# A change to a kernel

A Trainium2 kernel in raw Bass. Each change is traced through the code before it is run; then its result is given, and at the end why.

## The inputs

From the reference program:

~~~python
kernel_name = 'mk_seq_preln_d2_jaxref_r8_cf7c97'
~~~

The reference program's inputs, by name, type and shape:

~~~text
L0_attn_hidden_states: float32 [1, 1024, 512]
L0_attn_in_proj_w: float32 [10304, 512]
L0_attn_conv_weight: float32 [6144, 4]
L0_attn_conv_bias: float32 [6144]
L0_attn_dt_bias: float32 [64]
L0_attn_A_log: float32 [64]
L0_attn_D: float32 [64]
L0_attn_norm_weight: float32 [4096]
L0_attn_out_proj_w: float32 [512, 4096]
L0_ffn_gate_qweight: int32 [64, 1376]
L0_ffn_gate_scales: float32 [4, 1376]
L0_ffn_gate_qzeros: int32 [4, 172]
L0_ffn_gate_g_idx: int32 [512]
L0_ffn_up_qweight: int32 [64, 1376]
L0_ffn_up_scales: float32 [4, 1376]
L0_ffn_up_qzeros: int32 [4, 172]
L0_ffn_up_g_idx: int32 [512]
L0_ffn_down_qweight: int32 [172, 512]
L0_ffn_down_scales: float32 [10, 512]
L0_ffn_down_qzeros: int32 [10, 64]
L0_ffn_down_g_idx: int32 [1376]
L1_attn_Wq: float32 [512, 16, 32]
L1_attn_bq: float32 [16, 32]
L1_attn_Wk: float32 [512, 16, 8]
L1_attn_bk: float32 [16, 8]
L1_attn_Wv: float32 [512, 16, 8]
L1_attn_bv: float32 [16, 8]
L1_ffn_W_base: float32 [512, 512]
L1_ffn_b_base: float32 [512]
L1_ffn_W_router: float32 [8, 512]
L1_ffn_A: float32 [8, 16, 512]
L1_ffn_B: float32 [8, 512, 16]
~~~

## The kernel

This version passes the check below. Parts that the changes do not touch are left out, as marked.

~~~python
from contextlib import ExitStack
import numpy as np
import concourse.bass as bass
from concourse import mybir
F32 = mybir.dt.float32
F32R = mybir.dt.float32r
BF16 = mybir.dt.bfloat16
I32 = mybir.dt.int32
U32 = mybir.dt.uint32
ALU = mybir.AluOpType
ACT = mybir.ActivationFunctionType
AX = mybir.AxisListType
P = 128
L = 1024
D = 512
KT = D // P
HALF = L // 2
NC = L // P
CH = NC // 2
H = 64
HD = 64
G = 8
HG = H // G
GW = HG * HD
NS = 128
TAPS = 4
# ... lines 27 to 32 stand in the diff
NTHR = 63
KD = PART + PART * HG + NTHR
MASK = -32768.0
def wait(eng, sem, count):
    if isinstance(count, int) and count <= 0:
        return
    eng.wait_ge(sem, count)
def at(eng, value):
    return value if isinstance(value, int) else eng.snap(value)
def three_pass(pe, out, lhs, rhs, k_tiles):
    last = None
    for k in range(k_tiles):
        (lh, ll), (rh, rl) = lhs(k), rhs(k)
        for n, (a, b) in enumerate(((lh, rh), (lh, rl), (ll, rh))):
            last = pe.matmul(out, a, b, start=(k == 0 and n == 0), stop=(k == k_tiles - 1 and n == 2))
    return last
def mixer(nc, io, ctx, x_res, ident):
    def sb(name, shape, dt=F32):
        return ctx.enter_context(nc.sbuf_tensor(name, shape, dt))
    def pb(name):
        return ctx.enter_context(nc.psum_tensor(name, [P, 512], F32))
    def sem(name):
# ... lines 55 to 61 stand in the diff
    norm_w = sb("norm_scale", [P, G, GW // P])
    pre = sb("pre", [P, 2, HALF + TAPS - 1])
    halo = sb("halo", [P, TILES, TAPS - 1])
    conv = sb("conv", [P, 2, HALF])
    conv_th = sb("conv_th", [P, 2, HALF])
    xbc = sb("xbc", [P, TILES, L])
    d_lhs = sb("decay_lhs", [KD, 2, P], BF16)
    d_rhs = sb("decay_rhs", [KD, 2, HG * P], BF16)
    em = sb("em", [P, 2, HG * P])
    gm = sb("gm", [P, P])
    b_tok = sb("b_tok", [P, P])
    xs = sb("xs", [P, 2, GW])
    x_dt = sb("x_dt", [P, GW])
    x_w = sb("x_w", [P, GW])
    x_d = sb("x_d", [P, GW])
    y = sb("y", [P, 2, GW])
    gate_th = sb("gate_th", [P, GW])
    gate = sb("gate", [P, GW])
    z = sb("z", [P, GW])
    zt_hi = sb("zt_hi", [P, GW // P, P], F32R)
    zt_lo = sb("zt_lo", [P, GW // P, P], F32R)
    junk = sb("junk", [P, GW])
    state = sb("state", [P, GW])
    state_dec = sb("state_dec", [P, GW])
    dt_t = sb("dt_t", [P, NC, H])
    dtw_t = sb("dtw_t", [P, NC, H])
    ecum_t = sb("ecum_t", [P, NC, H])
    etot_t = sb("etot_t", [P, NC, H])
    head_g = sb("head_g", [P, 4, NC, HG])
    d_g = sb("d_g", [P, HG])
    tri = sb("tri_mask", [P, P])
    d_b = sb("d_b", [P, H])
    head_c = sb("head_consts", [P, 4])
    stats = sb("stats", [P, NC, 6])
    mean_var = sb("mean_var", [P, NC, 2])
    rstd = sb("rstd", [P, NC])
    m_half = sb("m_half", [P, 1])
    ss = sb("ss", [P, 2])
    ssv = sb("ssv", [P, 2])
    g_rstd = sb("g_rstd", [P, 2])
    xnt = xs
    p_tile, p_gate, p_d0, p_d1 = pb("p_tile"), pb("p_gate"), pb("p_d0"), pb("p_d1")
    p_x, p_in, p_y, p_gb = pb("p_x"), pb("p_in"), pb("p_y"), pb("p_gb")
    parts = nc.dram_tensor("cum_parts", [G, PART, HG, L], BF16, kind="Internal").ap()
    w_rows = io["w"].rearrange("n p c -> (n p) c")
# ... lines 107 to 118 stand in the diff
        sem(f"act_{k}") for k in ("xs", "e", "cin", "th", "tg", "zhi", "ss", "whi"))
    s_head = sem("ve_head")
    s_gm, s_m, s_halo, s_tap, s_xc, s_sg, s_zlo, s_res, s_t, s_y, s_z, s_stu, s_v, s_wloo = (
        sem(f"ve_{k}") for k in ("gm", "m", "halo", "tap", "xc", "sg", "zlo", "res", "t", "y", "z",
                                 "stu", "v", "wloo"))
    s_xdt, s_xw, s_xd, s_std, s_txd, s_rs, s_wlo = (
        sem(f"pool_{k}") for k in ("xdt", "xw", "xd", "std", "txd", "rs", "wlo"))
    MADE_IN = [(0, 1), (2, 3), (4,), (5,)]
    SPLIT_IN = {1: (0, 1), 2: (2, 3), 3: (4,), 4: (5,), 7: (6, 7, 8, 9)}
    LAST = NC * G - 1
    def half_cols(hf):
        return slice(hf * HALF, (hf + 1) * HALF)
    def conv_tiles(g, last, c):
        def made(c):
            if last and c >= CH:
                return []
            half = 2 * g + c // CH + 1
            return [(half * TILES + j, g + c // CH, j, 1 - c // CH) for j in MADE_IN[c % CH]]
        return (made(c - 1)[1:] if c % CH else []), made(c)
    def heads(k, c):
        return head_g[:, k, c, :].unsqueeze(2).broadcast_to([P, HG, HD])
# ... lines 140 to 157 stand in the diff
        for c in range(NC):
            sp.dma_start(x_res[:, c, :], io["x"][c * P:(c + 1) * P, :]).then_inc(s_x[c], 16)
            if c == 1:
                sp.dma_start(ident[:], io["ident"]).then_inc(s_const, 16)
                sp.dma_start(head_c[:, 0:2], io["head_c"]).then_inc(s_const, 16)
                sp.dma_start(z[:], io["w_dt"]).then_inc(s_const, 16)
        sp.dma_start(conv_w[:], io["conv_w"]).then_inc(s_const, 16)
        sp.dma_start(norm_w[:], io["norm_w"]).then_inc(s_const, 16)
        sp.dma_start(tri[:], io["tri"]).then_inc(s_const, 16)
        sp.dma_start(d_b[:], io["d"].broadcast_to([P, H])).then_inc(s_const, 16)
        for i in range(2):
            sp.dma_start(d_lhs[:, i, :], io["d_lhs"]).then_inc(s_dconst, 16)
# ... lines 170 to 183 stand in the diff
            wait(sp, s_d, n - 1)
            cs = slice(c * P, (c + 1) * P)
            sp.dma_start(d_lhs[PART:PART + PART * HG, c % 2, :],
                         parts.rearrange("g k h t -> (g k h) t")[bass.ds(lhs_row, PART * HG), cs])\
                .then_inc(s_dl[c % 2], 16)
            sp.dma_start(d_rhs[0:PART, c % 2, :].rearrange("k (h t) -> k h t", h=HG),
                         parts.rearrange("g k h t -> (g k) h t")[bass.ds(rhs_row, PART), :, cs])\
# ... lines 191 to 202 stand in the diff
        def group(g, last):
            for c in range(NC):
                if c + 2 < NC:
                    load_d(g, c + 2)
# ... lines 207 to 213 stand in the diff
                load_w(g, w)
        out_weights(0)
        group(0, False)
        with sp.Fori(1, G - 1) as g:
            out_weights(g)
            group(g, False)
        out_weights(G - 1)
        group(G - 1, True)
    @block.gpsimd
    def _(pool):
        def group(g, last):
            for c in range(NC):
                n = g * NC + c
                st = g * (NC - 1) + c
                if c > 0:
                    pool.wait_ge(s_stu, n)
                    pool.tensor_tensor(by_head(state_dec[:]), by_head(state[:]), heads(ETOT, c), ALU.mult)\
# ... lines 231 to 238 left out
                pool.tensor_tensor(by_head(x_dt[:]), by_head(xs[:, c % 2, :]), heads(DT, c), ALU.mult)\
# ... lines 240 to 243 left out
                pool.tensor_tensor(by_head(x_d[:]), by_head(xs[:, c % 2, :]),
                                   d_g[:].unsqueeze(2).broadcast_to([P, HG, HD]), ALU.mult)\
                    .then_inc(s_xd, 1)
                splits = () if last else SPLIT_IN.get(c, ())
                for w in splits[:2]:
                    w_rest(g + 1, w)
                if c > 0:
                    pool.wait_ge(s_t, st)
                    pool.wait_ge(s_xd, n + 1)
                    pool.tensor_tensor(y[:, c % 2, :], y[:, c % 2, :], x_d[:], ALU.add).then_inc(s_txd, 1)
                for w in splits[2:]:
                    w_rest(g + 1, w)
        def norm(m, slot):
            pool.wait_ge(s_v, m + 1)
            pool.tensor_tensor(g_rstd[:, slot:slot + 1], ssv[:, slot:slot + 1], m_half[:], ALU.pow).then_inc(s_rs, 1)
# ... lines 259 to 275 stand in the diff
        group(G - 1, True)
        norm(LAST, (NC - 1) % 2)
    @block.scalar
# ... lines 279 to 297 stand in the diff
            act.activation(conv_th[:, j % 2, :], conv[:, j % 2, :], ACT.Tanh).then_inc(s_th, 1)
        def z_round(m):
            act.wait_ge(s_zt, m + 1)
            act.activation(zt_hi[:].rearrange("p k t -> p (k t)"), p_in[:], ACT.Copy).then_inc(s_zhi, 1)
        def gate_tanh(m):
            act.wait_ge(s_gate, m + 1)
            wait(act, s_sg, m)
            act.activation(gate_th[:], p_gate[:], ACT.Tanh, scale=0.5).then_inc(s_tg, 1)
        def group(g, last):
            for c in range(NC):
                n = g * NC + c
                first = isinstance(g, int) and n == 0
                left, made = conv_tiles(g, last, c)
                splits = () if last else SPLIT_IN.get(c, ())
                for T, tg, j, _ in left:
                    tile_in(T, tg, j)
                act.wait_ge(s_xt, n + 1)
                wait(act, s_xd, n - 1)
                act.activation(xs[:, c % 2, :], p_x[:], ACT.Copy).then_inc(s_xs, 1)
                if not first:
# ... lines 318 to 320 left out
                for k, p in enumerate((p_d0, p_d1)):
                    act.activation(em[:, c % 2, k * 512:(k + 1) * 512], p[:], ACT.Exp).then_inc(s_e, 1)
# ... lines 323 to 328 left out
                for T, tg, j, _ in made[:1]:
                    tile_in(T, tg, j)
                    if not left:
                        tile_tanh(T, j)
                if c == 0:
                    wait(act, s_out, n)
                    w_round(g, TILES + KT)
                    w_round(g, TILES + KT + 1)
                for w in splits[2:]:
                    w_round(g + 1, w)
                act.wait_ge(s_y, n + 1)
                wait(act, s_ss, n)
                wait(act, s_v, n - 1)
                act.activation(junk[:], y[:, c % 2, :], ACT.Square, accum_out=ss[:, c % 2:c % 2 + 1])\
                    .then_inc(s_ss, 1)
                if left:
                    for T, tg, j, _ in made[:1]:
                        tile_tanh(T, j)
                if not (last and c == NC - 1):
                    gate_tanh(n + 1)
# ... lines 349 to 382 stand in the diff
            group(g, False)
        group(G - 1, True)
        z_round(LAST)
    @block.vector
    def _(ve):
        def first_taps(T, g, j, hf):
            s = j % 2
            wait(ve, s_tap, TAPS * (T - 1))
            if hf == 0:
                ve.memset(pre[:, s, 0:TAPS - 1], 0.0).then_inc(s_halo, 1)
            else:
                ve.tensor_copy(pre[:, s, 0:TAPS - 1], halo[:, j, :]).then_inc(s_halo, 1)
            ve.wait_ge(s_cin, 2 * (T + 1))
            ve.wait_ge(s_halo, T + 1)
            for k in range(TAPS - 2):
                tap(T, g, j, k)
        def tap(T, g, j, k):
            s = j % 2
            wait(ve, s_tap, TAPS * T + k)
            ve.scalar_tensor_tensor(out=conv[:, s, :], in0=pre[:, s, k:k + HALF],
                                    scalar=conv_w[:, bass.ds(g, 1), j, k],
                                    in1=conv[:, s, :], op0=ALU.mult, op1=ALU.add).then_inc(s_tap, 1)
        def last_tap(T, g, j, hf):
            tap(T, g, j, TAPS - 2)
            ve.tensor_copy(halo[:, j, :], pre[:, j % 2, HALF:HALF + TAPS - 1]).then_inc(s_tap, 1)
        def silu(T, g, j, hf):
            ve.wait_ge(s_th, T + 1)
            ve.scalar_tensor_tensor(out=xbc[:, j, half_cols(hf)], in0=conv_th[:, j % 2, :], scalar=1.0,
                                    in1=conv[:, j % 2, :], op0=ALU.add, op1=ALU.mult).then_inc(s_xc, 1)
        def variance(m, slot):
            ve.wait_ge(s_ss, m + 1)
            wait(ve, s_rs, m - 1)
            ve.tensor_scalar(ssv[:, slot:slot + 1], ss[:, slot:slot + 1], 1.0 / GW, EPS, ALU.mult, ALU.add)\
                .then_inc(s_v, 1)
        def z_rest(m):
            ve.wait_ge(s_zhi, m + 1)
            ve.tensor_tensor(zt_lo[:].rearrange("p k t -> p (k t)"), p_in[:],
                             zt_hi[:].rearrange("p k t -> p (k t)").bitcast(F32), ALU.subtract).then_inc(s_zlo, 1)
        def residual(m, c):
            ve.wait_ge(s_out, m + 1)
            ve.wait_ge(s_rs, m + 1)
            wait(ve, s_res, m)
            ve.scalar_tensor_tensor(out=x_res[:, c, :], in0=p_y[:], scalar=g_rstd[:, c % 2:c % 2 + 1],
                                    in1=x_res[:, c, :], op0=ALU.mult, op1=ALU.add).then_inc(s_res, 1)
        def gate_silu(m):
            ve.wait_ge(s_tg, m + 1)
            wait(ve, s_z, m)
            ve.scalar_tensor_tensor(out=gate[:], in0=gate_th[:], scalar=1.0, in1=p_gate[:],
                                    op0=ALU.add, op1=ALU.mult).then_inc(s_sg, 1)
# ... lines 432 to 438 stand in the diff
            wait(ve, s_xd, g * NC)
            wait(ve, s_t, g * (NC - 1))
            for k, a in enumerate((dt_t, dtw_t, ecum_t, etot_t)):
                ve.tensor_scalar(head_g[:, k, :, :], a[:, :, bass.ds(g * HG, HG)], 1.0, None, ALU.mult)\
                    .then_inc(s_head, 1)
            ve.tensor_scalar(d_g[:], d_b[:, bass.ds(g * HG, HG)], 1.0, None, ALU.mult).then_inc(s_head, 1)
            for c in range(NC):
                n = g * NC + c
                st = g * (NC - 1) + c
                first = isinstance(g, int) and n == 0
                left, made = conv_tiles(g, last, c)
                made = made[:1]
                if not first:
# ... lines 452 to 455 left out
                ve.tensor_tensor(gm[:], p_gb[:, 0:P], tri[:], ALU.mult).then_inc(s_gm, 1)
                ve.tensor_copy(b_tok[:], p_gb[:, P:2 * P]).then_inc(s_gm, 1)
                if not first:
# ... lines 459 to 487 left out
                if c > 0:
                    ve.wait_ge(s_std, st)
                    ve.tensor_tensor(state[:], p_x[:], state_dec[:], ALU.add).then_inc(s_stu, 1)
# ... lines 491 to 501 left out
                if c > 0:
                    ve.wait_ge(s_txd, st)
                    ve.tensor_tensor(y[:, c % 2, :], y[:, c % 2, :], p_y[:], ALU.add).then_inc(s_y, 1)
                else:
# ... lines 506 to 508 left out
                    ve.tensor_tensor(y[:, c % 2, :], x_d[:], p_y[:], ALU.add).then_inc(s_y, 1)
                ve.wait_ge(s_y, n + 1)
                ve.wait_ge(s_sg, n + 1)
                wait(ve, s_zt, n)
                ve.tensor_tensor(z[:], y[:, c % 2, :], gate[:], ALU.mult).then_inc(s_z, 1)
                if left:
                    for tile in made:
                        last_tap(*tile)
                        silu(*tile)
                if not (last and c == NC - 1):
                    gate_silu(n + 1)
# ... lines 520 to 555 stand in the diff
        ve.tensor_scalar(t_dt, t_w, -1.0, None, ALU.add).then_inc(dt_ve, 1)
        ve.reciprocal(t_rem, t_w).then_inc(dt_ve, 1)
        ve.wait_ge(dt_ve, 7)
        ve.tensor_tensor(t_dt, t_e, t_dt, ALU.subtract).then_inc(dt_ve, 1)
        ve.wait_ge(dt_ve, 8)
        ve.tensor_tensor(t_dt, t_dt, t_rem, ALU.mult).then_inc(dt_ve, 1)
        ve.wait_ge(dt_ve, 9)
        ve.wait_ge(dt_ac, 4)
        ve.tensor_tensor(t_dt, t_dt, t_r, ALU.add).then_inc(dt_ve, 1)
        ve.tensor_scalar(t_v, t_v, 0.0, None, ALU.max).then_inc(dt_ve, 1)
# ... lines 566 to 598 stand in the diff
            group(g, False)
        group(G - 1, True)
        variance(LAST, (NC - 1) % 2)
        z_rest(LAST)
# ... lines 603 to 614 stand in the diff
            pe.wait_ge(s_z, m + 1)
            for k in range(GW // P):
                mm = pe.transpose(p_in[:, k * P:(k + 1) * P], z[:, k * P:(k + 1) * P], ident[:])
            mm.then_inc(s_zt, 1)
        def gate_product(m, c):
            wait(pe, s_sg, m)
# ... lines 621 to 626 stand in the diff
                       lambda k: (w_hi[:, TILES + KT + k, :], w_lo[:, TILES + KT + k, :]), GW // P).then_inc(s_out, 1)
        def group(g, last):
            for c in range(NC):
                n = g * NC + c
                first = isinstance(g, int) and n == 0
                left, made = conv_tiles(g, last, c)
                cs = slice(c * P, (c + 1) * P)
                if c % CH == 0:
                    pe.wait_ge(s_xc, (2 * g + c // CH + 1) * TILES)
                wait(pe, s_stu, n)
# ... lines 637 to 642 stand in the diff
                pe.wait_ge(s_dl[c % 2], 32 * (g * (NC // 2) + c // 2 + 1))
                wait(pe, s_e, 2 * n)
                for k, p in enumerate((p_d0, p_d1)):
# ... lines 646 to 655 stand in the diff
                if not first:
                    out_product(n - 1)
                if c > 0:
                    pe.wait_ge(s_stu, n)
                    pe.wait_ge(s_zlo, n)
                    pe.matmul(p_in[:], xbc[:, TC, cs], state[:], start=True, stop=True).then_inc(s_inter, 1)
                pe.wait_ge(s_gm, 2 * (n + 1))
                pe.wait_ge(s_xw, n + 1)
                pe.wait_ge(s_xs, n + 1)
                pe.matmul(p_x[:], b_tok[:], x_w[:], start=True, stop=True).then_inc(s_stn, 1)
                pe.wait_ge(s_m, 2 * (n + 1))
                pe.wait_ge(s_xdt, n + 1)
                wait(pe, s_res, n)
                for h in range(HG):
# ... lines 670 to 681 stand in the diff
        for c in range(NC):
            pe.wait_ge(ln_xn, c + 1)
            wait(pe, ln_lo, c - 1)
# ... lines 685 to 707 stand in the diff
        group(0, False)
        with pe.Fori(1, G - 1) as g:
            group(g, False)
        group(G - 1, True)
        z_transpose(LAST)
        out_product(LAST)
INTER = 1376
# ... lines 715 to 719 left out
def swiglu_up(nc, io, ctx, x_res, h, wd_hi, wd_lo, ident):
    def sb(name, shape, dt=F32):
        return ctx.enter_context(nc.sbuf_tensor(name, shape, dt))
    def pb(name):
        return ctx.enter_context(nc.psum_tensor(name, [P, 512], F32))
    def sem(name):
        return ctx.enter_context(nc.semaphore(name))
# ... lines 727 to 732 left out
    w_hi = sb("f_w_hi", [P, 2, 512], F32R)
    w_lo = sb("f_w_lo", [P, 2, 512], F32R)
    g_th = sb("g_th", [P, 2, HALF])
    g_act = sb("g_act", [P, 2, HALF])
    rows = sb("f_rows", [P, 2, D])
# ... lines 738 to 750 left out
    stats = sb("f_stats", [P, NC, 6])
    mean_var = sb("f_mean_var", [P, NC, 2])
    rstd = sb("f_rstd", [P, NC])
    m_half = sb("f_m_half", [P, 1])
# ... lines 755 to 764 left out
    f_zero = sem("f_zero")
    f_small, f_gi, f_sc, f_sc2, f_zp, f_split = (sem(f"f_{k}") for k in ("small", "gi", "sc", "sc2", "zp", "split"))
    ln_st, ln_var, ln_rs, ln_xn, ln_tr, ln_hi, ln_lo = (sem(f"fln_{k}") for k in "abcdefg")
    s_q = [sem(f"f_q{m}") for m in range(3)]
    s_dq, s_g, s_u = (sem(f"f_pe_{k}") for k in ("dq", "g", "u"))
    s_unp, s_wz, s_wf, s_ga, s_h = (sem(f"f_ve_{k}") for k in ("unp", "wz", "wf", "ga", "h"))
    s_hi, s_th, s_lo, s_lod = sem("f_act_hi"), sem("f_act_th"), sem("f_pool_lo"), sem("f_ve_lod")
# ... lines 772 to 788 left out
    def _(sp):
        def load_q(t, m):
            row = at(sp, (3 * t + m) * P)
            wait(sp, s_unp, 3 * t + m - 2)
            sp.dma_start(q[:, m, :], q_rows[bass.ds(row, P), :]).then_inc(s_q[m], 16)
# ... lines 794 to 799 left out
        sp.dma_start(gi_gu, io["gi_gu"].broadcast_to([PART * GU, 2 * D])).then_inc(f_gi, 16)
        sp.dma_start(gi_d0, io["gi_d"][:, 0:L].broadcast_to([PART * GD, L])).then_inc(f_gi, 16)
        sp.dma_start(gi_d1, io["gi_d"][:, L:NI].broadcast_to([PART * GD, NI - L])).then_inc(f_gi, 16)
# ... lines 803 to 808 left out
        sp.wait_ge(f_sc, 32 * PART)
# ... lines 810 to 812 left out
        sp.dma_start(sc_d[0:PART * GD, :], sd_dram.rearrange("k p n -> (k p n)").rearrange("(r n) -> r n", n=D)).then_inc(f_sc2, 16)
# ... lines 814 to 819 left out
    def _(pool):
# ... lines 821 to 824 left out
        pool.memset(m_half[:], -0.5).then_inc(ln_rs, 1)
        for a in (sc_d, zp_d, hot_d):
            pool.memset(a[:], 0.0).then_inc(f_zero, 1)
        pool.wait_ge(ln_var, NC + 1)
        pool.wait_ge(ln_rs, 1)
        pool.tensor_tensor(rstd[:], rstd[:], m_half[:].broadcast_to([P, NC]), ALU.pow).then_inc(ln_rs, 1)
# ... lines 831 to 838 left out
    def _(act):
        def round_w(t, m, slot):
# ... lines 841 to 844 left out
            act.activation(dest(wd_hi, w_hi, t, m), wf[:, slot, :], ACT.Copy).then_inc(s_hi, 1)
        def tanh(t, hf):
            act.wait_ge(s_g, 2 * t + hf + 1)
            wait(act, s_ga, 2 * t + hf - 1)
            act.activation(g_th[:, hf, :], p_g[hf][:], ACT.Tanh, scale=0.5).then_inc(s_th, 1)
        for c in range(NC):
            act.wait_ge(ln_tr, c + 1)
            act.activation(xn_hi[:, :, c * P:(c + 1) * P], p_g[c % 2][:].rearrange("p (k t) -> p k t", k=KT),
                           ACT.Copy).then_inc(ln_hi, 1)
# ... lines 854 to 864 left out
    def _(ve):
        def dequant(t, m, slot):
# ... lines 867 to 874 left out
            ve.tensor_tensor(wz[:, slot, :], q4[:, slot, :], p_z[slot][:], ALU.subtract).then_inc(s_wz, 1)
# ... lines 876 to 880 left out
            ve.tensor_tensor(wf[:, slot, :], wz[:, slot, :], p_s[slot][:], ALU.mult).then_inc(s_wf, 1)
        ve.wait_ge(f_small, 96)
        src = sc_raw
        for k in range(PART):
            wait(ve, f_split, 2 * k)
            ve.tensor_copy(sc_part[k][:], src[:]).then_inc(f_split, 1)
            if k < PART - 1:
                ve.wait_ge(f_split, 2 * k + 1)
                ve.tensor_tensor(sc_rest[:], src[:], sc_part[k][:], ALU.subtract).then_inc(f_split, 1)
            src = sc_rest
# ... lines 891 to 893 left out
        for gi, hot, groups, col in ((gi_gu, hot_gu[:], GU, 0), (gi_d0, hot_d[0:PART * GD, 0:L], GD, 1),
# ... lines 895 to 897 left out
            ve.tensor_scalar(below, gi, 0.0, float(groups), ALU.is_lt, ALU.mult).then_inc(f_zp, 1)
            ve.wait_ge(f_zp, n + 1)
            ve.tensor_tensor(below, below, gi, ALU.add).then_inc(f_zp, 1)
# ... lines 901 to 914 left out
        for c in range(NC):
            ve.bn_stats(stats[:, c, :], x_res[:, c, :]).then_inc(ln_st, 1)
        for c in range(NC):
            ve.wait_ge(ln_st, c + 1)
            ve.bn_aggr(mean_var[:, c, :], stats[:, c, :]).then_inc(ln_var, 1)
        ve.wait_ge(ln_var, NC)
        ve.tensor_scalar(rstd[:], mean_var[:, :, 1], EPS, None, ALU.add).then_inc(ln_var, 1)
        ve.wait_ge(ln_rs, 2)
        def ln_rest(c):
            ve.wait_ge(ln_hi, c + 1)
            ve.tensor_tensor(xn_lo[:, :, c * P:(c + 1) * P], p_g[c % 2][:].rearrange("p (k t) -> p k t", k=KT),
                             xn_hi[:, :, c * P:(c + 1) * P].bitcast(F32), ALU.subtract).then_inc(ln_lo, 1)
        for c in range(NC):
            wait(ve, ln_tr, c - 1)
            ve.tensor_scalar(rows[:, c % 2, :], x_res[:, c, :], mean_var[:, c, 0:1], rstd[:, c:c + 1],
                             ALU.subtract, ALU.mult).then_inc(ln_xn, 1)
# ... lines 931 to 935 left out
        def gate(t, hf):
            ve.wait_ge(s_th, 2 * t + hf + 1)
            wait(ve, s_h, 2 * t + hf - 1)
            ve.scalar_tensor_tensor(out=g_act[:, hf, :], in0=g_th[:, hf, :], scalar=1.0, in1=p_g[hf][:],
                                    op0=ALU.add, op1=ALU.mult).then_inc(s_ga, 1)
        def down_rest(t, slot):
            ve.wait_ge(s_hi, 3 * t + 3)
            ve.tensor_tensor(wd_lo[:, bass.ds(t, 1), :].rearrange("p a n -> p (a n)"), wf[:, slot, :],
                             dest(wd_hi, w_hi, t, 2).bitcast(F32), ALU.subtract).then_inc(s_lod, 1)
        def inner(t, hf):
            ve.wait_ge(s_u, 2 * t + hf + 1)
            ve.wait_ge(s_ga, 2 * t + hf + 1)
            ve.scalar_tensor_tensor(out=h[:, bass.ds(t, 1), half_of(hf)].rearrange("p a t -> p (a t)"),
                                    in0=g_act[:, hf, :], scalar=0.5, in1=p_u[hf][:],
                                    op0=ALU.mult, op1=ALU.mult).then_inc(s_h, 1)
# ... lines 951 to 963 left out
    def _(pe):
        def spread(t, m, slot):
# ... lines 966 to 976 left out
            for k in range(KT):
                r = slice(m * D + k * P, m * D + (k + 1) * P)
                mm = pe.matmul(p_s[slot][:, k * P:(k + 1) * P], hot_gu[:, r], sc_gu[:, cols], start=True, stop=True)
            mm.then_inc(s_dq, 1)
        def product(t, m, hf):
            p, done = ((p_g, s_g), (p_u, s_u))[m]
            wait(pe, (s_ga, s_h)[m], 2 * t + hf - 1)
            if hf == 0:
                pe.wait_ge(s_lo, 2 * t + m + 1)
            three_pass(pe, p[hf][:],
                       lambda k: (w_hi[:, m, k * P:(k + 1) * P], w_lo[:, m, k * P:(k + 1) * P]),
                       lambda k: (xn_hi[:, k, half_of(hf)], xn_lo[:, k, half_of(hf)]), KT).then_inc(done, 1)
        for c in range(NC):
            pe.wait_ge(ln_xn, c + 1)
            wait(pe, ln_lo, c - 1)
            for k in range(KT):
                mm = pe.transpose(p_g[c % 2][:, k * P:(k + 1) * P], rows[:, c % 2, k * P:(k + 1) * P], ident[:])
# ... lines 994 to 1024 left out
def token_tiles(nc, io, ctx, x_res, h, wd_hi, wd_lo, ident):
    def sb(name, shape, dt=F32):
        return ctx.enter_context(nc.sbuf_tensor(name, shape, dt))
    def pb(name):
        return ctx.enter_context(nc.psum_tensor(name, [P, 512], F32))
    def sem(name):
        return ctx.enter_context(nc.semaphore(name))
# ... lines 1032 to 1055 left out
    m_half = sb("t_m_half", [P, 1])
# ... lines 1057 to 1070 left out
        sem(f"t_ve_{k}") for k in ("add", "ln2", "n2", "lo2", "qkv", "m1", "s", "den", "att", "x3", "ln3",
                                   "n3", "lo3", "rt", "hw", "lo4", "fin"))
# ... lines 1073 to 1289 left out
    def _(pe):
        def step(i):
            b, c, d = i - 1, i - 2, i - 3
            if live(b):
                pe.wait_ge(v_n2, b + 1)
                wait(pe, v_lo2, b)
                for k in range(KT):
                    mm = pe.transpose(p_t2[:, k * P:(k + 1) * P], rows2[:, k * P:(k + 1) * P], ident[:])
# ... lines 1298 to 1307 left out
            if live(c):
                pe.wait_ge(v_n3, c + 1)
                wait(pe, v_lo3, c)
                for k in range(KT):
                    mm = pe.transpose(p_t3[:, k * P:(k + 1) * P], rows3[:, k * P:(k + 1) * P], ident[:])
                mm.then_inc(s_t3, 1)
            if live(d):
                pe.wait_ge(v_lo4, d + 1)
                for n, (x, w) in enumerate(((hw_hi, wl_hi), (hw_hi, wl_lo), (hw_lo, wl_hi))):
                    mm = pe.matmul(p_c[:], x[:], w[:], start=False, stop=(n == 2))
# ... lines 1318 to 1325 left out
            if live(c):
# ... lines 1327 to 1333 left out
                for k in range(KT):
                    for n, (x, w) in enumerate(((n3_hi, wb_hi), (n3_hi, wb_lo), (n3_lo, wb_hi))):
                        mm = pe.matmul(p_c[:], x[:, k, :], w[:, k, :], start=(k == 0 and n == 0), stop=False)
                mm.then_inc(s_c, 1)
        pipeline(step)
def program(nc, io, stages=4):
    with ExitStack() as outer:
        def sb(ctx, name, shape, dt=F32):
            return ctx.enter_context(nc.sbuf_tensor(name, shape, dt))
        x_res = sb(outer, "x_res", [P, NC, D])
        ident = sb(outer, "identity", [P, P])
# ... lines 1345 to 1430 left out
~~~

## The check

Each version is built for the chip and then run in the instruction-level simulator with its race detector on. The run must end, and the outputs must be finite and agree with the reference within bounds. A version can fail by a data race, a semaphore race, a deadlock, NaN or inf, wrong values, a read of memory that it has not written, or a refusal by the build. The simulator fills memory that was never written with NaN and refuses most reads of bytes that still belong to an earlier tile. The race detector takes semaphore waits and drains, with what follows from them, as order. Queue order serves between TensorE's matmuls and transposes, except in the row-tile case below; on another engine it does not order a compute instruction's write after an earlier compute instruction's read, whatever the distance. It also counts as data races, when nothing orders them, two engines on one PSUM bank and 32-partition quadrant, reads included; two matmuls from different row tiles of one tiling mode into one bank and quadrant; and two Pool instructions in which different Q7 cores both read or both write the same 16 partitions, the cores being counted from each operand's start partition. A wait on an engine's compute instruction covers its earlier compute instructions. Most reads of SBUF or PSUM bytes last written under another tensor's name are refused, padding included.

## Change 1, to the kernel above

~~~diff
--- before.py
+++ after.py
@@ -27,6 +27,7 @@
 TILES = GW // P + 2
 TB, TC = TILES - 2, TILES - 1
 WT = TILES + KT + GW // P
+RAW = 4
 EPS = 1e-5
 LOG_FLOOR = -87.0
 PART = 3
@@ -55,7 +56,7 @@
         return ctx.enter_context(nc.semaphore(name))
     xn_hi = sb("xn_hi", [P, KT, L], F32R)
     xn_lo = sb("xn_lo", [P, KT, L], F32R)
-    w_raw = sb("w_raw", [P, 2, 512])
+    w_raw = sb("w_raw", [P, RAW, 512])
     w_hi = sb("w_hi", [P, WT, 512], F32R)
     w_lo = sb("w_lo", [P, WT, 512], F32R)
     conv_w = sb("conv_taps", [P, G, TILES, TAPS + 1])
@@ -107,12 +108,13 @@
     s_x = [sem(f"s_x{i}") for i in range(NC)]
     s_const = sem("s_const")
     s_halved = sem("s_halved")
-    s_raw = [sem("s_raw0"), sem("s_raw1")]
+    s_raw = [sem(f"s_raw{i}") for i in range(RAW)]
     s_dl = [sem("s_dl0"), sem("s_dl1")]
     s_parts = sem("s_parts")
     s_dconst = sem("s_dconst")
     ln_st, ln_var, ln_rs, ln_xn, ln_tr, ln_hi, ln_lo = (sem(f"ln_{k}") for k in "abcdefg")
     dt_mm, dt_ve, dt_ac, dt_tp = (sem(f"dt_{k}") for k in ("mm", "ve", "ac", "tp"))
+    s_split_dt = sem("s_split_dt")
     s_xt, s_gb, s_d, s_prj, s_gate, s_zt, s_out, s_inter, s_intra, s_stn = (
         sem(f"pe_{k}") for k in ("xt", "gb", "d", "prj", "gate", "zt", "out", "inter", "intra", "stn"))
     s_xs, s_e, s_cin, s_th, s_tg, s_zhi, s_ss, s_whi = (
@@ -140,18 +142,15 @@
     DT, DTW, ECUM, ETOT = range(4)
     def by_head(ap):
         return ap.rearrange("p (h d) -> p h d", h=HG)
-    def rows(ap):
-        return ap.rearrange("p (a t) -> p a t", a=2)
-    t_v = xbc[0:H, 0:2, HALF:L]
-    t_a = xbc[0:H, 2:4, HALF:L]
-    t_dt = xbc[0:H, 4:6, HALF:L]
-    t_e = rows(em[0:H, 0, :])
-    t_cum = rows(em[0:H, 1, :])
-    t_w = y[0:H, :, :]
-    t_r = pre[0:H, :, 0:HALF]
-    t_rem = conv[0:H, :, :]
-    t_parts = [rows(x[0:H, 0:GW].bitcast(BF16)) for x in (x_dt, x_w, x_d)]
-    t_mask = rows(junk[0:H, :].bitcast(BF16))
+    t_v, t_a, t_dt, t_r, t_rem = (xbc[:, j, HALF:L] for j in range(5))
+    def by_half(a):
+        return a[:].rearrange("p (a c) h -> p a c h", a=2)
+    def transposed(p):
+        return p[:].rearrange("p (c a h) -> p a c h", c=CH, a=2)
+    t_e, t_cum = em[:, 0, 0:HALF], em[:, 1, 0:HALF]
+    t_w = y[:, 0, :]
+    t_parts = [x[:, 0:GW // 2].bitcast(BF16) for x in (x_dt, x_w, x_d)]
+    t_mask = junk[:, 0:GW // 2].bitcast(BF16)
     block = ctx.enter_context(nc.Block())
     @block.sync
     def _(sp):
@@ -170,14 +169,13 @@
             sp.dma_start(d_rhs[:, i, :], io["d_rhs"]).then_inc(s_dconst, 16)
         def load_w(g, w):
             row = at(sp, (g * WT + w) * P)
-            if w < 2:
-                split, count = s_wloo, g * (GW // P) - 1 + w
-            elif w < TILES + KT + 2:
-                split, count = s_wlo, g * (TILES + KT) + w - 1
+            if w >= RAW:
+                split, count = s_wlo, g * (TILES + KT) + w - RAW + 1
             else:
-                split, count = s_wloo, g * (GW // P) + w - TILES - KT - 1
+                before = w + (WT - 1 - w) // RAW * RAW
+                split, count = s_wloo, (g - 1) * (GW // P) + before - TILES - KT + 1
             wait(sp, split, at(sp, count))
-            sp.dma_start(w_raw[:, w % 2, :], w_rows[bass.ds(row, P), :]).then_inc(s_raw[w % 2], 16)
+            sp.dma_start(w_raw[:, w % RAW, :], w_rows[bass.ds(row, P), :]).then_inc(s_raw[w % RAW], 16)
         def load_d(g, c):
             n = g * NC + c
             lhs_row, rhs_row = at(sp, g * PART * HG), at(sp, g * PART)
@@ -191,12 +189,12 @@
                 .then_inc(s_dl[c % 2], 16)
         for w in range(TILES + KT):
             load_w(0, w)
-        wait(sp, dt_ve, 15)
         for k in range(PART):
-            for g in range(G):
-                sp.dma_start(parts[g, k].rearrange("h (a t) -> h a t", a=2), t_parts[k][g * HG:(g + 1) * HG])\
+            wait(sp, dt_ve, 13 + k)
+            for a in range(2):
+                sp.dma_start(parts[:, k, :, a * HALF:(a + 1) * HALF], t_parts[k][a * H:(a + 1) * H, :])\
                     .then_inc(s_parts, 16)
-        sp.wait_ge(s_parts, 16 * PART * G)
+        sp.wait_ge(s_parts, 16 * PART * 2)
         sp.wait_ge(s_dconst, 64)
         load_d(0, 0)
         load_d(0, 1)
@@ -207,7 +205,7 @@
                 elif not last:
                     load_d(g + 1, c + 2 - NC)
                 if not last:
-                    for w in {0: (0, 1), 1: (2, 3), 2: (4, 5), 3: (6, 7), 7: (8, 9)}.get(c, ()):
+                    for w in {0: (0, 1, 2, 3), 1: (4, 5), 2: (6, 7), 4: (8, 9)}.get(c, ()):
                         load_w(g + 1, w)
         def out_weights(g):
             for w in range(TILES + KT, WT):
@@ -259,17 +257,16 @@
         def w_rest(g, w):
             n = g * WT + w
             pool.wait_ge(s_whi, n + 1)
-            pool.tensor_tensor(w_lo[:, w, :], w_raw[:, w % 2, :], w_hi[:, w, :].bitcast(F32), ALU.subtract)\
+            pool.tensor_tensor(w_lo[:, w, :], w_raw[:, w % RAW, :], w_hi[:, w, :].bitcast(F32), ALU.subtract)\
                 .then_inc(s_wlo, 1)
         pool.memset(m_half[:], -0.5).then_inc(ln_rs, 1)
-        for w in range(2):
+        pool.wait_ge(ln_rs, 1)
+        for c in range(NC):
+            pool.wait_ge(ln_var, 2 * (c + 1))
+            pool.tensor_tensor(rstd[:, c:c + 1], rstd[:, c:c + 1], m_half[:], ALU.pow).then_inc(ln_rs, 1)
+        for w in range(TILES + KT):
             w_rest(0, w)
-        pool.wait_ge(ln_var, NC + 1)
-        pool.wait_ge(ln_rs, 1)
-        pool.tensor_tensor(rstd[:], rstd[:], m_half[:].broadcast_to([P, NC]), ALU.pow).then_inc(ln_rs, 1)
-        for w in range(2, TILES + KT):
-            w_rest(0, w)
-        pool.wait_ge(s_parts, 16 * PART * G)
+        pool.wait_ge(s_parts, 16 * PART * 2)
         group(0, False)
         with pool.Fori(1, G - 1) as g:
             group(g, False)
@@ -279,19 +276,20 @@
     def _(act):
         def w_round(g, w):
             n = g * WT + w
-            act.wait_ge(s_raw[w % 2], 16 * (g * (WT // 2) + w // 2 + 1))
+            act.wait_ge(s_raw[w % RAW], 16 * (g * len(range(w % RAW, WT, RAW)) + w // RAW + 1))
             if w < TILES + KT:
-                act.activation(w_hi[:, w, :], w_raw[:, w % 2, :], ACT.Copy).then_inc(s_whi, 1)
+                act.activation(w_hi[:, w, :], w_raw[:, w % RAW, :], ACT.Copy).then_inc(s_whi, 1)
             else:
                 k = w - TILES - KT
-                act.activation(w_hi[:, w, :], w_raw[:, w % 2, :], ACT.Copy, scale=norm_w[:, bass.ds(g, 1), k])\
+                act.activation(w_hi[:, w, :], w_raw[:, w % RAW, :], ACT.Copy, scale=norm_w[:, bass.ds(g, 1), k])\
                     .then_inc(s_whi, 1)
-        def tile_in(T, g, j):
+        def tile_in(T, g, j, bank=0):
+            p = (p_tile, p_d1)[bank]
             s = j % 2
             act.wait_ge(s_prj, T + 1)
             wait(act, s_xc, T - 1)
-            act.activation(pre[:, s, TAPS - 1:], p_tile[:], ACT.Copy).then_inc(s_cin, 1)
-            act.activation(conv[:, s, :], p_tile[:], ACT.Identity, bias=conv_w[:, bass.ds(g, 1), j, TAPS],
+            act.activation(pre[:, s, TAPS - 1:], p[:], ACT.Copy).then_inc(s_cin, 1)
+            act.activation(conv[:, s, :], p[:], ACT.Identity, bias=conv_w[:, bass.ds(g, 1), j, TAPS],
                            scale=conv_w[:, bass.ds(g, 1), j, TAPS - 1]).then_inc(s_cin, 1)
         def tile_tanh(T, j):
             act.wait_ge(s_tap, TAPS * (T + 1))
@@ -349,34 +347,34 @@
                 if c == 0:
                     w_round(g, TILES + KT + 2)
                     w_round(g, TILES + KT + 3)
-        w_round(0, 0)
-        w_round(0, 1)
         for c in range(NC):
             act.wait_ge(ln_tr, c + 1)
             act.activation(xn_hi[:, :, c * P:(c + 1) * P], (p_x, p_in)[c % 2][:].rearrange("p (k t) -> p k t", k=KT),
                            ACT.Copy).then_inc(ln_hi, 1)
+            if c >= CH:
+                w_round(0, c - CH)
         act.wait_ge(s_halved, 2)
-        w_round(0, 2)
-        w_round(0, 3)
         act.wait_ge(dt_ve, 4)
         act.activation(t_e, t_v, ACT.Abs).then_inc(dt_ac, 1)
         act.wait_ge(dt_ac, 1)
         act.activation(t_e, t_e, ACT.Exp, scale=-1.0).then_inc(dt_ac, 1)
         act.activation(head_c[:, 3:4], head_c[:, 1:2], ACT.Exp).then_inc(dt_ac, 1)
+        act.wait_ge(dt_ve, 5)
+        act.activation(t_r, t_w, ACT.Ln).then_inc(dt_ac, 1)
         w_round(0, 4)
         w_round(0, 5)
-        act.wait_ge(dt_ve, 5)
-        act.activation(t_r, t_w, ACT.Ln).then_inc(dt_ac, 1)
-        for w in range(6, TILES + KT):
+        tile_in(0, 0, 0, 0)
+        tile_in(1, 0, 1, 1)
+        for w in range(TILES, TILES + KT):
             w_round(0, w)
         act.wait_ge(dt_tp, 4)
-        act.activation(ecum_t[:].rearrange("p c h -> p (c h)"), p_y[:], ACT.Exp).then_inc(dt_ac, 1)
-        act.activation(dtw_t[:].rearrange("p c h -> p (c h)"), p_gb[:], ACT.Exp).then_inc(dt_ac, 1)
-        act.activation(etot_t[:].rearrange("p c h -> p (c h)"), p_d0[:], ACT.Exp).then_inc(dt_ac, 1)
-        act.wait_ge(dt_ve, 15)
+        act.activation(by_half(ecum_t), transposed(p_y), ACT.Exp).then_inc(dt_ac, 1)
+        act.activation(by_half(dtw_t), transposed(p_gb), ACT.Exp).then_inc(dt_ac, 1)
+        act.activation(by_half(etot_t), transposed(p_d0), ACT.Exp).then_inc(dt_ac, 1)
         for j in range(TILES):
-            tile_in(j, 0, j)
             tile_tanh(j, j)
+            if j + 2 < TILES:
+                tile_in(j + 2, 0, j + 2, j % 2)
         gate_tanh(0)
         group(0, False)
         with act.Fori(1, G - 1) as g:
@@ -432,7 +430,7 @@
         def w_rest(g, w):
             k = w - TILES - KT
             ve.wait_ge(s_whi, g * WT + w + 1)
-            ve.scalar_tensor_tensor(out=w_lo[:, w, :], in0=w_raw[:, w % 2, :], scalar=norm_w[:, bass.ds(g, 1), k],
+            ve.scalar_tensor_tensor(out=w_lo[:, w, :], in0=w_raw[:, w % RAW, :], scalar=norm_w[:, bass.ds(g, 1), k],
                                     in1=w_hi[:, w, :].bitcast(F32), op0=ALU.mult, op1=ALU.subtract)\
                 .then_inc(s_wloo, 1)
         def group(g, last):
@@ -520,36 +518,42 @@
                 if c == 0:
                     w_rest(g, TILES + KT + 2)
                     w_rest(g, TILES + KT + 3)
-        for c in range(NC):
-            ve.wait_ge(s_x[c], 16)
-            ve.bn_stats(stats[:, c, :], x_res[:, c, :]).then_inc(ln_st, 1)
-            ve.wait_ge(ln_st, c + 1)
-            ve.bn_aggr(mean_var[:, c, :], stats[:, c, :]).then_inc(ln_var, 1)
-        ve.wait_ge(ln_var, NC)
-        ve.tensor_scalar(rstd[:], mean_var[:, :, 1], EPS, None, ALU.add).then_inc(ln_var, 1)
-        ve.wait_ge(s_const, 16 * 7)
-        ve.tensor_scalar(conv_w[:], conv_w[:], 0.5, None, ALU.mult).then_inc(s_halved, 1)
-        ve.tensor_scalar(norm_w[:], norm_w[:], 0.5, None, ALU.mult).then_inc(s_halved, 1)
-        ve.tensor_copy(w_hi[:, WT - 1, :], z[:]).then_inc(ln_st, 1)
-        ve.wait_ge(ln_st, NC + 1)
-        ve.tensor_tensor(w_lo[:, WT - 1, :], z[:], w_hi[:, WT - 1, :].bitcast(F32), ALU.subtract)\
-            .then_inc(dt_ve, 1)
-        ve.wait_ge(ln_rs, 2)
         def ln_rest(c):
             ve.wait_ge(ln_hi, c + 1)
             ve.tensor_tensor(xn_lo[:, :, c * P:(c + 1) * P], (p_x, p_in)[c % 2][:].rearrange("p (k t) -> p k t", k=KT),
                              xn_hi[:, :, c * P:(c + 1) * P].bitcast(F32), ALU.subtract).then_inc(ln_lo, 1)
-        for c in range(NC):
-            wait(ve, ln_tr, c - 1)
-            ve.tensor_scalar(xnt[:, c % 2, :], x_res[:, c, :], mean_var[:, c, 0:1], rstd[:, c:c + 1],
-                             ALU.subtract, ALU.mult).then_inc(ln_xn, 1)
-            if c > 0:
-                ln_rest(c - 1)
-        ln_rest(NC - 1)
+        for c in range(NC + 2):
+            if c < NC:
+                ve.wait_ge(s_x[c], 16)
+                ve.bn_stats(stats[:, c, :], x_res[:, c, :]).then_inc(ln_st, 1)
+            if 2 <= c:
+                ln_rest(c - 2)
+            if c < NC:
+                ve.wait_ge(ln_st, c + 1)
+                ve.bn_aggr(mean_var[:, c, :], stats[:, c, :]).then_inc(ln_var, 1)
+                ve.wait_ge(ln_var, 2 * c + 1)
+                ve.tensor_scalar(rstd[:, c:c + 1], mean_var[:, c, 1:2], EPS, None, ALU.add).then_inc(ln_var, 1)
+            if 1 <= c <= NC:
+                ve.wait_ge(ln_rs, c + 1)
+                wait(ve, ln_tr, c - 2)
+                ve.tensor_scalar(xnt[:, (c - 1) % 2, :], x_res[:, c - 1, :], mean_var[:, c - 1, 0:1],
+                                 rstd[:, c - 1:c], ALU.subtract, ALU.mult).then_inc(ln_xn, 1)
+            if c == CH:
+                ve.wait_ge(s_const, 16 * 7)
+                ve.tensor_scalar(conv_w[:], conv_w[:], 0.5, None, ALU.mult).then_inc(s_halved, 1)
+                ve.tensor_scalar(norm_w[:], norm_w[:], 0.5, None, ALU.mult).then_inc(s_halved, 1)
+            if c == CH + 1:
+                ve.tensor_copy(w_hi[:, WT - 1, :], z[:]).then_inc(dt_ve, 1)
+                ve.memset(t_mask, 1.0).then_inc(dt_ve, 1)
+                ve.wait_ge(dt_ve, 2)
+                ve.tensor_tensor(w_lo[:, WT - 1, :], z[:], w_hi[:, WT - 1, :].bitcast(F32), ALU.subtract)\
+                    .then_inc(s_split_dt, 1)
+                ve.memset(t_mask[:, 0:HALF:P], 0.0).then_inc(s_split_dt, 1)
         for a in range(2):
+            rows = slice(a * H, (a + 1) * H)
             ve.wait_ge(dt_mm, a + 1)
-            ve.tensor_scalar(t_v[:, a, :], (p_d0, p_d1)[a][0:H, :], head_c[0:H, 0:1], None, ALU.add).then_inc(dt_ve, 1)
-        ve.memset(t_mask, 1.0).then_inc(dt_ve, 1)
+            ve.tensor_scalar(t_v[rows], (p_d0, p_d1)[a][rows, :], head_c[rows, 0:1], None, ALU.add)\
+                .then_inc(dt_ve, 1)
         ve.wait_ge(dt_ac, 2)
         ve.tensor_scalar(t_w, t_e, 1.0, None, ALU.add).then_inc(dt_ve, 1)
         ve.wait_ge(dt_ve, 5)
@@ -566,33 +570,35 @@
         ve.wait_ge(dt_ve, 11)
         ve.tensor_tensor(t_dt, t_dt, t_v, ALU.add).then_inc(ln_st, 1)
         ve.tensor_scalar(head_c[:, 2:3], head_c[:, 3:4], -1.0, None, ALU.mult).then_inc(ln_st, 1)
-        ve.memset(t_mask[:, :, 0:HALF:P], 0.0).then_inc(ln_st, 1)
+        ve.wait_ge(ln_st, NC + 2)
+        ve.tensor_scalar(t_a, t_dt, head_c[:, 2:3], LOG_FLOOR, ALU.mult, ALU.max).then_inc(ln_st, 1)
+        ve.wait_ge(ln_st, NC + 3)
+        ve.wait_ge(s_split_dt, 2)
+        ve.tensor_tensor_scan(t_cum, t_mask, t_a, 0.0, ALU.mult, ALU.add).then_inc(ln_st, 1)
         ve.wait_ge(ln_st, NC + 4)
-        ve.tensor_scalar(t_a, t_dt, head_c[0:H, 2:3], LOG_FLOOR, ALU.mult, ALU.max).then_inc(ln_st, 1)
-        ve.wait_ge(ln_st, NC + 5)
-        for a in range(2):
-            ve.tensor_tensor_scan(t_cum[:, a, :], t_mask[:, a, :], t_a[:, a, :], 0.0, ALU.mult, ALU.add)\
-                .then_inc(ln_st, 1)
-        ve.wait_ge(ln_st, NC + 7)
-        cum_c = t_cum.rearrange("p a (c t) -> p (a c) t", t=P)
-        ve.tensor_tensor(t_rem.rearrange("p a (c t) -> p (a c) t", t=P), cum_c[:, :, P - 1:P].broadcast_to([H, NC, P]),
+        cum_c = t_cum.rearrange("p (c t) -> p c t", t=P)
+        ve.tensor_tensor(t_rem.rearrange("p (c t) -> p c t", t=P), cum_c[:, :, P - 1:P].broadcast_to([P, CH, P]),
                          cum_c, ALU.subtract).then_inc(dt_ve, 1)
         ve.tensor_copy(t_parts[0], t_cum).then_inc(dt_ve, 1)
         ve.wait_ge(dt_ve, 13)
         ve.tensor_tensor(t_r, t_cum, t_parts[0], ALU.subtract).then_inc(ln_st, 1)
-        ve.wait_ge(ln_st, NC + 8)
+        ve.wait_ge(ln_st, NC + 5)
         ve.tensor_copy(t_parts[1], t_r).then_inc(dt_ve, 1)
         ve.wait_ge(dt_ve, 14)
         ve.tensor_tensor(t_parts[2], t_r, t_parts[1], ALU.subtract).then_inc(dt_ve, 1)
+        first_taps(0, 0, 0, 0)
+        last_tap(0, 0, 0, 0)
         ve.wait_ge(dt_tp, 4)
-        ve.tensor_copy(dt_t[:].rearrange("p c h -> p (c h)"), p_gate[:]).then_inc(dt_ve, 1)
+        ve.tensor_copy(by_half(dt_t), transposed(p_gate)).then_inc(dt_ve, 1)
+        for j in range(TILES):
+            if j + 1 < TILES:
+                first_taps(j + 1, 0, j + 1, 0)
+                last_tap(j + 1, 0, j + 1, 0)
+            silu(j, 0, j, 0)
         ve.wait_ge(dt_ac, 7)
         ve.wait_ge(dt_ve, 16)
         ve.tensor_tensor(dtw_t[:], dtw_t[:], dt_t[:], ALU.mult).then_inc(dt_ve, 1)
-        for j in range(TILES):
-            first_taps(j, 0, j, 0)
-            last_tap(j, 0, j, 0)
-            silu(j, 0, j, 0)
+        ve.wait_ge(dt_ve, 17)
         gate_silu(0)
         group(0, False)
         with ve.Fori(1, G - 1) as g:
@@ -603,12 +609,12 @@
         residual(LAST, NC - 1)
     @block.tensor
     def _(pe):
-        def conv_tile(T, g, j, hf):
-            wait(pe, s_cin, 2 * T)
+        def conv_tile(T, g, j, hf, bank=None):
+            wait(pe, s_cin, 2 * T if bank is None else 2 * (T - 1))
             if hf == 0:
                 pe.wait_ge(s_whi, g * WT + j + 1)
                 pe.wait_ge(s_wlo, g * (TILES + KT) + j + 1)
-            three_pass(pe, p_tile[:],
+            three_pass(pe, (p_d1 if bank else p_tile)[:],
                        lambda k: (w_hi[:, j, k * P:(k + 1) * P], w_lo[:, j, k * P:(k + 1) * P]),
                        lambda k: (xn_hi[:, k, half_cols(hf)], xn_lo[:, k, half_cols(hf)]), KT).then_inc(s_prj, 1)
         def z_transpose(m):
@@ -621,6 +627,13 @@
             cs = slice(c * P, (c + 1) * P)
             three_pass(pe, p_gate[:], lambda k: (xn_hi[:, k, cs], xn_lo[:, k, cs]),
                        lambda k: (w_hi[:, TILES + k, :], w_lo[:, TILES + k, :]), KT).then_inc(s_gate, 1)
+        def next_gate(g, last, n, c):
+            if c + 1 < NC:
+                gate_product(n + 1, c + 1)
+            elif not last:
+                pe.wait_ge(s_whi, (g + 1) * WT + TILES + KT)
+                pe.wait_ge(s_wlo, (g + 2) * (TILES + KT))
+                gate_product(n + 1, 0)
         def out_product(m):
             pe.wait_ge(s_zlo, m + 1)
             three_pass(pe, p_y[:], lambda k: (zt_hi[:, k, :], zt_lo[:, k, :]),
@@ -637,6 +650,8 @@
                 for j in range(GW // P):
                     mm = pe.transpose(p_x[:, j * P:(j + 1) * P], xbc[:, j, cs], ident[:])
                 mm.then_inc(s_xt, 1)
+                if not first:
+                    z_transpose(n - 1)
                 wait(pe, s_gm, 2 * n)
                 pe.transpose(p_gb[:, P:2 * P], xbc[:, TB, cs], ident[:])
                 pe.matmul(p_gb[:, 0:P], xbc[:, TB, cs], xbc[:, TC, cs], start=True, stop=True).then_inc(s_gb, 1)
@@ -646,10 +661,10 @@
                     mm = pe.matmul(p[:], d_lhs[:, c % 2, :], d_rhs[:, c % 2, k * 512:(k + 1) * 512],
                                    start=True, stop=True)
                 mm.then_inc(s_d, 1)
-                if not first:
-                    z_transpose(n - 1)
                 for tile in made[:1]:
                     conv_tile(*tile)
+                if not made:
+                    next_gate(g, last, n, c)
                 if c == 1:
                     pe.wait_ge(s_whi, (g + 1) * WT)
                     pe.wait_ge(s_wloo, (g + 1) * (GW // P))
@@ -670,12 +685,8 @@
                     mm = pe.matmul(p_y[:, h * HD:(h + 1) * HD], em[:, c % 2, h * P:(h + 1) * P],
                                    x_dt[:, h * HD:(h + 1) * HD], start=True, stop=True)
                 mm.then_inc(s_intra, 1)
-                if c + 1 < NC:
-                    gate_product(n + 1, c + 1)
-                elif not last:
-                    pe.wait_ge(s_whi, (g + 1) * WT + TILES + KT)
-                    pe.wait_ge(s_wlo, (g + 2) * (TILES + KT))
-                    gate_product(n + 1, 0)
+                if made:
+                    next_gate(g, last, n, c)
                 for tile in made[1:]:
                     conv_tile(*tile)
         pe.wait_ge(s_const, 16 * 7)
@@ -685,23 +696,25 @@
             for k in range(KT):
                 mm = pe.transpose((p_x, p_in)[c % 2][:, k * P:(k + 1) * P], xnt[:, c % 2, k * P:(k + 1) * P], ident[:])
             mm.then_inc(ln_tr, 1)
-        pe.wait_ge(dt_ve, 1)
+        pe.wait_ge(s_split_dt, 1)
         for a in range(2):
             pe.wait_ge(ln_lo, CH * (a + 1))
             three_pass(pe, (p_d0, p_d1)[a][:],
                        lambda k: (w_hi[:, WT - 1, k * P:(k + 1) * P], w_lo[:, WT - 1, k * P:(k + 1) * P]),
                        lambda k: (xn_hi[:, k, half_cols(a)], xn_lo[:, k, half_cols(a)]), KT).then_inc(dt_mm, 1)
         conv_tile(0, 0, 0, 0)
+        pe.wait_ge(dt_ve, 4)
+        conv_tile(1, 0, 1, 0, 1)
         pe.wait_ge(dt_ve, 12)
         for src, dst in ((t_dt, p_gate), (t_cum, p_y), (t_rem, p_gb), (None, p_d0)):
-            for c in range(NC):
-                a, b = c // CH, (c % CH) * P
-                rows_c = src[:, a, b:b + P] if src is not None \
-                    else t_cum[:, a, b + P - 1:b + P].broadcast_to([H, P])
-                mm = pe.transpose(dst[:, c * H:(c + 1) * H], rows_c, ident[0:H, 0:H])
+            for b in range(CH):
+                rows_c = src[:, b * P:(b + 1) * P] if src is not None \
+                    else t_cum[:, (b + 1) * P - 1:(b + 1) * P].broadcast_to([P, P])
+                mm = pe.transpose(dst[:, b * P:(b + 1) * P], rows_c, ident[:])
             mm.then_inc(dt_tp, 1)
-        for j in range(1, TILES):
-            conv_tile(j, 0, j, 0)
+        for j in range(2, TILES):
+            conv_tile(j, 0, j, 0, j % 2)
+        pe.wait_ge(dt_ve, 16)
         pe.wait_ge(s_whi, TILES + KT)
         pe.wait_ge(s_wlo, TILES + KT)
         gate_product(0, 0)
~~~

### Trace

1. Hunks in order.
- `RAW = 4`; `w_raw` grows to four slots, with one `s_raw` per slot. New `s_split_dt`.
- The dt scratch views move to 128 partitions: `t_v, t_a, t_dt, t_r, t_rem` in `xbc[:, 0..4, HALF:L]`, the rest in `em`, `y`, `x_dt/x_w/x_d` and `junk`. New views `by_half` and `transposed`.
- `load_w` counts; `parts` stores (6 DMAs); prefetch schedule `{0: (0,1,2,3), 1: (4,5), 2: (6,7), 4: (8,9)}`.
- Pool: per-chunk `rstd` pow, then ten `w_rest`.
- Act: `w_round` counts, `tile_in` bank, the prologue order, three Exps through the new views.
- Vector: fused layernorm loop, dt chain, `dt_t` copy, tile loop.
- PE: `conv_tile` bank, `next_gate`, earlier `z_transpose`, four 128x128 transposes per source.

2. Raw slots. H=64, G=8, HG=8, GW=512, TILES=6, KT=4, WT=14. Slots 0 and 1 are used 4 times per group, slots 2 and 3 three times. `len(range(w % RAW, WT, RAW))` gives 4, 4, 3, 3, so for g=1, w=2 the wait is 16*(3+0+1)=64, the fourth load of slot 2. For w>=4 the earlier user is w-4<=9, always a `s_wlo` split, with count 10g+w-3: this is `w - RAW + 1`. For w=0..3 the earlier users are 12, 13, 10, 11, and the counts are 4(g-1)+3, 4, 1, 2, as the formula gives. This closes.

3. Can the prefetch order deadlock? At c=0, `load_w(g+1, 0)` needs `s_wloo` 4g+3, made by Vector at the end of chunk 0. That chunk needs only decay rows and weights whose loads are issued earlier. At c=1, w=4 and 5 need splits 0 and 1, which `SPLIT_IN[1]` gives in chunk 1. At c=4, w=9 needs split 5, made in chunk 4. `out_weights(g)` needs splits 6 to 9, made at c=7 of the earlier group. In the prologue, loads 4 to 9 need splits that follow `w_round(0, 0..5)`, and none of those rounds waits on a later load. No cycle.

4. Layernorm loop. For chunk c, `bn_aggr` makes `ln_var` 2c+1 and EPS makes 2c+2. Pool waits `2 * (c + 1)` and makes `ln_rs` c+2. Vector in trip c waits `ln_rs` c+1, the pow of chunk c-1. At c=1 that is 2; at c=8 it is 9, the last. `xnt` slot (c-1)%2 waits `ln_tr` c-2, the transpose of chunk c-3, the slot's last reader. `ln_rest(c-2)` precedes xn(c-1) and needs only the earlier trip. This closes.

5. dt counters. `dt_ve`: copy 1, mask 2, `t_v` 3 and 4, `t_w` 5, then 6 to 11 as printed, `t_rem` 12, parts 13, 14, 15, `dt_t` 16, `dtw_t` 17. `ln_st`: 8 stats, then 9 to 13; the waits NC+2 to NC+5 agree. The scan waits `s_split_dt` 2, so the mask zeros are in place. The `z` read for `w_lo` is covered by the same wait before z is rewritten.

6. Rows 64 to 127. `p_d1[64:128]` is now the dt of the second half, which needs `w_dt` columns 64 to 127 of each k block and `head_c` rows 64 to 127 to repeat the heads. The matmul already took all 128 columns. How the host fills `w_dt` is left out, so no finding rests on it.

7. `parts` store. `parts[:, k, :, a*HALF:(a+1)*HALF]` is 8 x 8 x 512, and the source is 64 x 512. Row a*64 + g*8 + h meets (g, h) in flat order, and the counts agree. The Trainium skill says of DMA that k is the largest number up to 16 that divides both sides' slowest dims. Row order is right.

8. Two-bank prologue tiles. `conv_tile(1, 0, 1, 0, 1)` writes `p_d1` after `dt_ve` 4, both reads of p_d0 and p_d1. Tile j>=2 waits `s_cin` 2(j-1), both reads of tile j-2, the same bank. Act's `tile_in(2)` follows `s_xc` 1, so slot 0 of `pre`, `conv` and `conv_th` is free. Vector does taps 0, taps 1, silu 0, taps 2, silu 1; each tanh needs only its own taps. Group 0's decay matmul into `p_d1` follows `s_xc` 6, after `tile_in(5)`. `gate_product(0, 0)` waits `dt_ve` 16, the read of `p_gate`. No race or cycle.

9. PE moves. `z_transpose(n - 1)` needs `s_z` n, which rests on chunk n-1's own results and not on the gb or decay of n; `s_z` n also covers p_in's earlier readers. `next_gate` runs early only when `made` is empty, in the last group from c=4; `gate_product` waits `s_sg`, so `p_gate` is free. Both close.

10. Layout of the transposes. Trip b takes `src[:, b*P:(b+1)*P]`, rows a*64+h, and writes `dst[:, b*P:(b+1)*P]`. So column b*128 + a*64 + h holds the head value of chunk a*4+b. The column blocks of 64 therefore hold chunks 0, 4, 1, 5, 2, 6, 3, 7.

11. Do the views undo this? `by_half` is `"p (a c) h -> p a c h"`, free dims 2 x 4 x 64 with a outer. `transposed` is `"p (c a h) -> p c a h"`, free dims 4 x 2 x 64 with c outer. The source is not permuted at all; its walk is plain column order. The destination walk is also plain order of `dt_t`. Element by element, destination (a=0, c=1), chunk 1, receives source position (c=0, a=1), which is chunk 4. Chunk 2 gets chunk 1, chunk 3 gets 5, chunk 4 gets 2, chunk 5 gets 6, chunk 6 gets 3; only 0 and 7 are right.

12. Who uses these? `dt_t`, `dtw_t`, `ecum_t` and `etot_t` all go through the pair, and `head_g[:, k, c, :]` takes them by chunk. `x_dt` in chunk 1 is scaled by dt of chunk 4's tokens, and the state decay is that of other chunks. No later line permutes back. The decay matrices from `parts` keep the right order, so the errors do not cancel. The values stay finite.

13. Could the unlike dims 2x4x64 and 4x2x64 be refused instead? The counts agree, 512 each, and the Trainium skill states no rule that the dims of an input and an output must match. A refusal would be a builder check that no printed line shows; it remains the second possibility.

14. Weighing: the semaphores, slots and banks close. The certain fault on every schedule is the chunk permutation between `by_half` and `transposed`, which gives six of eight chunks another chunk's dt and decays. The forecast is finite wrong values, with a refusal over the unlike shapes behind it.

Verdict before the run: it gives wrong values (chance of passing: 5 in 100).

### Result

The version passed the check.

## Why change 1 passed

A near version failed with a data race:

~~~text
PsumBankConflict: PSUM bank conflict (core 0): PE WRITE(p_gate) and the earlier PE WRITE(p_gate) both use PSUM bank 1, partitions 0-31, and nothing orders them: the earlier instruction is PE instruction #84 and engine PE is only synchronized with PE instructions through #56. PSUM collision: two Tensor Engine matmuls from different row tiles (stationary operands at SBUF partitions 0 and 64, tiling mode 64x128) write the same PSUM bank quadrant (partitions 0-127 and 0-127) without ordering. The PE array runs different row tiles of one tiling mode concurrently; on trn2 this is NRT error 1004 (PSUM_COLLISION) at 4 or more fp32 columns per matmul and silently wrong sums at 1-2 columns.
[cut]
~~~

From that version to this one (the hunks that bear on the fault; one other is left out):

~~~diff
--- before.py
+++ after.py
@@ -144,4 +144,8 @@
         return ap.rearrange("p (h d) -> p h d", h=HG)
     t_v, t_a, t_dt, t_r, t_rem = (xbc[:, j, HALF:L] for j in range(5))
+    def by_half(a):
+        return a[:].rearrange("p (a c) h -> p a c h", a=2)
+    def transposed(p):
+        return p[:].rearrange("p (c a h) -> p a c h", c=CH, a=2)
     t_e, t_cum = em[:, 0, 0:HALF], em[:, 1, 0:HALF]
     t_w = y[:, 0, :]
@@ -365,7 +369,7 @@
             w_round(0, w)
         act.wait_ge(dt_tp, 4)
-        act.activation(ecum_t[:].rearrange("p c h -> p (c h)"), p_y[:], ACT.Exp).then_inc(dt_ac, 1)
-        act.activation(dtw_t[:].rearrange("p c h -> p (c h)"), p_gb[:], ACT.Exp).then_inc(dt_ac, 1)
-        act.activation(etot_t[:].rearrange("p c h -> p (c h)"), p_d0[:], ACT.Exp).then_inc(dt_ac, 1)
+        act.activation(by_half(ecum_t), transposed(p_y), ACT.Exp).then_inc(dt_ac, 1)
+        act.activation(by_half(dtw_t), transposed(p_gb), ACT.Exp).then_inc(dt_ac, 1)
+        act.activation(by_half(etot_t), transposed(p_d0), ACT.Exp).then_inc(dt_ac, 1)
         for j in range(TILES):
             tile_tanh(j, j)
@@ -586,5 +590,5 @@
         last_tap(0, 0, 0, 0)
         ve.wait_ge(dt_tp, 4)
-        ve.tensor_copy(dt_t[:].rearrange("p c h -> p (c h)"), p_gate[:]).then_inc(dt_ve, 1)
+        ve.tensor_copy(by_half(dt_t), transposed(p_gate)).then_inc(dt_ve, 1)
         for j in range(TILES):
             if j + 1 < TILES:
@@ -703,9 +708,8 @@
         pe.wait_ge(dt_ve, 12)
         for src, dst in ((t_dt, p_gate), (t_cum, p_y), (t_rem, p_gb), (None, p_d0)):
-            for c in range(NC):
-                rows, b = slice(c // CH * H, (c // CH + 1) * H), (c % CH) * P
-                rows_c = src[rows, b:b + P] if src is not None \
-                    else t_cum[rows, b + P - 1:b + P].broadcast_to([H, P])
-                mm = pe.transpose(dst[:, c * H:(c + 1) * H], rows_c, ident[rows, rows])
+            for b in range(CH):
+                rows_c = src[:, b * P:(b + 1) * P] if src is not None \
+                    else t_cum[:, (b + 1) * P - 1:(b + 1) * P].broadcast_to([P, P])
+                mm = pe.transpose(dst[:, b * P:(b + 1) * P], rows_c, ident[:])
             mm.then_inc(dt_tp, 1)
         for j in range(2, TILES):
~~~

The riskiest place is the set of head transposes once the scratch fills 128 partitions. The near version read the second half with `rows` 64 to 127 and `ident[rows, rows]`. Its stationary operands therefore started at partitions 0 and 64, while all eight transposes of a source wrote one bank such as `p_gate`. The message names exactly that: row tiles at 0 and 64, mode 64x128, one bank quadrant, unordered. Of the two writes it numbers only the earlier, #84; the eight-trip loop is the only printed code that writes `p_gate` from stationary operands at partitions 0 and 64.

The kernel before the change used `ident[0:H, 0:H]` with sources in `0:H`, so every transpose sat in one row tile. This version uses `src[:, b * P:(b + 1) * P]` with `ident[:]`: K=128, the whole array, no separate row tiles.

The deciding rule is in the message, and the Trainium skill's PSUM page agrees: different row tiles must not write one bank × quadrant at once.

The price is column order b, a, h. `"p (c a h) -> p a c h"` steps the PSUM source as a, c, h, and `by_half` gives the same dims 2 x 4 x 64. Destination chunk a*4+c receives source column c*128 + a*64 + h, which is that chunk.

On a chip. No chip run of this version is shown, and a pass in the simulator leaves that open.

The trace in hindsight. Step 11 is wrong. It gives `transposed` as `"p (c a h) -> p c a h"`, dims 4 x 2 x 64, and says "The source is not permuted at all". The printed pattern is `"p (c a h) -> p a c h"`, with dims 2 x 4 x 64. Destination (a=0, c=1), chunk 1, receives source column 1*128 + 0*64 + h, which step 10 itself assigns to chunk 1. Rereading the right-hand side of the arrow would have shown it.

Step 12's wrong scaling and step 13's unlike shapes both rest on that misreading; the passing version has neither fault. Step 14 repeats the permutation as certain.

No step asked which PE row tile the transposes use. Step 10 traced only their layout, although sources that all start at partition 0, here with K=128, are what keeps the bank safe. The counts in steps 2 to 5 hold on recount.

To carry over. When PE transposes that share a PSUM bank move to other source partitions, check the start partition and K of each stationary operand for differing row tiles. When a layout is permuted back through a view, copy the pattern's right-hand side exactly and map one non-trivial index.
